# A change to a kernel

A Trainium2 kernel in raw Bass. Each change is traced through the code before it is run; then its result is given, and at the end why.

## The inputs

From the reference program:

~~~python
kernel_name = 'mk_decoder_postln_d1_seqx_r4_0bc2cd'
~~~

The reference program's inputs, by name, type and shape:

~~~text
x: float32 [32, 112, 256]
ctx_1024: float32 [32, 375, 256]
mask_BxS2_bf1: bool [32, 375]
L0_attn_W_in: float32 [256, 256]
L0_attn_Kx: float32 [128, 1, 3]
L0_attn_Kz: float32 [128, 1, 3]
L0_attn_W_xproj: float32 [32, 128]
L0_attn_W_dt: float32 [128, 16]
L0_attn_b_dt: float32 [128]
L0_attn_A_log: float32 [128, 8]
L0_attn_D: float32 [128]
L0_attn_W_out: float32 [256, 256]
L0_xattn_Wq: float32 [256, 1024]
L0_xattn_Wk: float32 [256, 1024]
L0_xattn_Wv: float32 [256, 1024]
L0_xattn_Wo: float32 [1024, 256]
L0_xattn_inv_temp: float32 [16]
L0_ffn_Wr: float32 [256, 8]
L0_ffn_br: float32 [8]
L0_ffn_W1: float32 [8, 256, 1024]
L0_ffn_b1: float32 [8, 1024]
L0_ffn_W2: float32 [8, 1024, 256]
L0_ffn_b2: float32 [8, 256]
~~~

## The kernel

This version passes the check below. Parts that the changes do not touch are left out, as marked.

~~~python
from contextlib import ExitStack
import concourse.bass as bass
from concourse import mybir
F32 = mybir.dt.float32
BF16 = mybir.dt.bfloat16
I32 = mybir.dt.int32
U8 = mybir.dt.uint8
ALU = mybir.AluOpType
ACT = mybir.ActivationFunctionType
AX_X = mybir.AxisListType.X
B, T, C = 32, 112, 256
S2 = 375
# ... lines 13 to 20 left out
H, DH = 16, 64
INNERX = H * DH
PAIRS = H // 2
SC, NSC = 125, 3
TOPK = 32
# ... lines 26 to 40 left out
GONE = -3e38
# ... lines 42 to 44 left out
def wait_apart(eng, met, *waits):
    waits = [(sem, value if isinstance(value, int) else eng.to_reg(value)) for sem, value in waits]
# ... lines 47 to 52 left out
        def sb(name, shape, dt=F32):
            return ctx.enter_context(nc.sbuf_tensor(name, shape, dt))
# ... lines 55 to 67 left out
class Routing:
    def __init__(self, nc, ctx, xres, logits, xg):
        def sb(name, shape, dt=F32):
            return ctx.enter_context(nc.sbuf_tensor("r_" + name, shape, dt))
# ... lines 72 to 87 left out
        self.before = sb("before", [T, E, B])
# ... lines 89 to 116 left out
    def choose(self, dve, chunk):
        lo, hi = CHUNKS[chunk]
        nb = hi - lo
        def step(ins):
            self.step(dve, ins)
        def over_e(a):
            return a.unsqueeze(2).to_broadcast([T, nb, E])
        first_b = self.first[0:T, :].unsqueeze(1).to_broadcast([T, nb, E])
# ... lines 125 to 132 left out
        step(dve.tensor_tensor(tmp, tmp, first_b, ALU.mult))
        step(dve.tensor_reduce(where[0], tmp, AX_X, ALU.max))
        step(dve.tensor_tensor(pick[0], over_e(where[0]), first_b, ALU.is_equal))
        step(dve.scalar_tensor_tensor(rest, pick[0], GONE, lg, ALU.mult, ALU.add))
        step(dve.tensor_reduce(val[1], rest, AX_X, ALU.max))
        step(dve.tensor_tensor(tmp, rest, over_e(val[1]), ALU.is_equal))
        step(dve.tensor_tensor(tmp, tmp, first_b, ALU.mult))
        step(dve.tensor_reduce(where[1], tmp, AX_X, ALU.max))
        step(dve.tensor_tensor(pick[1], over_e(where[1]), first_b, ALU.is_equal))
        step(dve.tensor_tensor(self.sel[:, lo:hi, :], pick[0], pick[1], ALU.add))
# ... lines 143 to 155 left out
    def exps(self, act, chunk):
        lo, hi = CHUNKS[chunk]
        self.chosen(act, chunk, VAL_STEP)
        act.activation(self.gap[:, lo:hi], self.gap[:, lo:hi], ACT.Exp).then_inc(self.exp_done, 1)
    def rank_chunk(self, dve, chunk, bank):
        lo, hi = CHUNKS[chunk]
        nb = hi - lo
        be = nb * E
# ... lines 164 to 166 left out
        count, upto, before, rank = self.count[chunk], self.upto[chunk], self.before[:, :, lo:hi], self.rank[:, lo:hi, :]
# ... lines 168 to 170 left out
        step(dve.tensor_tensor_scan(upto[:].rearrange("p e b -> p (e b)"), self.reset[chunk][:].rearrange("p e b -> p (e b)"),
                                    count[:].rearrange("p e b -> p (e b)"), 0.0, ALU.mult, ALU.add))
        step(dve.tensor_tensor(before, upto[:], count[:], ALU.subtract))
        if chunk:
            size = CHUNKS[0][1] - CHUNKS[0][0]
            step(dve.tensor_tensor(before, before, self.upto[0][:, :, size - 1:size].to_broadcast([T, E, nb]), ALU.add))
        dve.tensor_tensor(rank, bank[0:T, 0:be].rearrange("p (b e) -> p b e", e=E), before.rearrange("p e b -> p b e"),
                          ALU.add).then_inc(self.count_read, 1)
        dve.wait_ge(self.count_read, chunk + 1)
        for c in range(2):
            step(dve.tensor_tensor(self.tmp[:, lo:hi, :], rank, self.pick[c][:, lo:hi, :], ALU.mult))
            step(dve.tensor_reduce(rankc[:, c, :], self.tmp[:, lo:hi, :], AX_X, ALU.add))
        step(dve.tensor_scalar(over, rankc, float(CAP), float(E * CAP), ALU.is_ge, ALU.mult))
        step(dve.tensor_scalar(slot_f, self.where[:, :, lo:hi], -float(CAP), float(E * CAP), ALU.mult, ALU.add))
        step(dve.tensor_tensor(slot_f, slot_f, rankc, ALU.add))
        step(dve.tensor_tensor(self.slot[:, :, lo:hi], slot_f, over, ALU.add))
        xres = self.xres
        dve.wait_ge(self.exp_done, chunk + 1)
        step(dve.tensor_scalar(self.den[:, lo:hi], self.gap[:, lo:hi], 1.0, None, ALU.add))
        step(dve.reciprocal(xres[:, lo:hi, GATE1], self.den[:, lo:hi]))
        step(dve.tensor_tensor(xres[:, lo:hi, GATE2], self.gap[:, lo:hi], xres[:, lo:hi, GATE1], ALU.mult))
# ... lines 192 to 197 left out
class AttentionInputs:
    LOADS = 16 * 9
    def __init__(self, nc, ctx):
        def sb(name, shape, dt=F32):
            return ctx.enter_context(nc.sbuf_tensor("x_" + name, shape, dt))
# ... lines 203 to 208 left out
        self.temp = sb("temp", [128, H])
        self.mask_u8 = sb("mask_u8", [B, S2], U8)
        self.pick = sb("pick", [128, B, T], BF16)
        self.ctx = [sb(f"ctx_sb{i}", [128, KC, S2]) for i in range(2)]
        self.loaded = ctx.enter_context(nc.semaphore("x_att_loaded"))
        self.ctx_loaded = [ctx.enter_context(nc.semaphore(f"x_ctx_loaded{i}")) for i in range(2)]
    def load(self, sp, ins):
# ... lines 216 to 220 left out
        sp.dma_start(self.temp[:], ins["inv_temp"].rearrange("(a h) -> a h", a=1).to_broadcast([128, H])).then_inc(self.loaded, 16)
# ... lines 222 to 226 left out
        src = ins["ctxT"].rearrange("b (k p) s -> b p k s", p=128)
        for b in range(2):
            sp.dma_start(self.ctx[b][:], src[b]).then_inc(self.ctx_loaded[b], 16)
def state_space_phase(nc, xres, ident_sb, att, ins, xT, x, W_inT, Kx, Kz, W_xprojT, W_dtT, b_dt, A_log, D, W_outT, rows_sel, ident, fin, xg):
    ctx = ExitStack()
    with ctx:
        def sb(name, shape, dt=F32):
            return ctx.enter_context(nc.sbuf_tensor("m_" + name, shape, dt))
# ... lines 235 to 299 left out
        def is_first(k, below=1):
            return isinstance(k, int) and k < below
        block = ctx.enter_context(nc.Block())
        @block.sync
        def _(sp):
            def load(k, q):
                xt_src = xT.rearrange("(k p) n -> p k n", p=128)
                x_src = x.rearrange("b t c -> t b c")
                if isinstance(k, int):
# ... lines 309 to 414 left out
        def _(act):
            def pad_copy(k):
# ... lines 417 to 419 left out
                for half in range(2):
                    act.activation(pad[:, half, :, 1:T + 1], h_ps[:, half, 0:GT].rearrange("p (b t) -> p b t", b=GB),
                                   ACT.Copy).then_inc(pad_done, 1)
# ... lines 423 to 428 left out
            def low_rank(k):
# ... lines 430 to 432 left out
                act.activation(bc[:], y_ps[0:BC_ROWS, 0:GT], ACT.Tanh, scale=bc_sign[:, 0:1]).then_inc(bc_done, 1)
                act.activation(dt_sb[DT_AT:DT_AT + RANK, :], y_ps[DT_AT:DT_AT + RANK, 0:GT], ACT.Copy).then_inc(dt_done, 1)
            def soft(k):
                act.wait_ge(dcap_done, k + 1)
                act.activation(dl[:, 1, :], dl[:, 0, :], ACT.Exp).then_inc(exp_done, 1)
                act.wait_ge(exp_done, k + 1)
                act.activation(dl[:, 2, :], dl[:, 1, :], ACT.Ln, bias=1.0).then_inc(log_done, 1)
            def decays(k, q):
# ... lines 441 to 443 left out
                for s in range(NSTATE):
                    last = act.activation(decay[q][:, s, :], dl[:, 0, :], ACT.Exp, scale=aneg[:, s:s + 1])
                last.then_inc(decay_done, 1)
            def y_copy(k):
# ... lines 448 to 450 left out
                act.activation(y[:], y_ps[:, 0:GT], ACT.Copy).then_inc(y_done, 1)
            def project(a):
# ... lines 453 to 456 left out
                act.activation(atmp[:, 0, :], atmp[:, 0, :], ACT.Exp, scale=-1.0).then_inc(a_step, 1)
                act.wait_ge(a_step, 2)
                act.activation(atmp[:, 0, :], atmp[:, 0, :], ACT.Ln, bias=1.0).then_inc(a_step, 1)
# ... lines 460 to 512 left out
        def _(dve):
            def convolve(k):
                for tap in range(TAPS):
                    for half in range(2):
                        src = pad[:, half, :, tap:tap + T]
                        dst = conv[:, half, :].rearrange("p (b t) -> p b t", b=GB)
                        w = taps[:, half, tap:tap + 1]
                        if tap == 0:
# ... lines 521 to 523 left out
                            dve.tensor_scalar(dst, src, w, None, ALU.mult).then_inc(taps_done, 1)
                        else:
                            dve.wait_ge(taps_done, k * 4 + (tap - 1) * 2 + half + 1)
                            dve.scalar_tensor_tensor(dst, src, w, dst, ALU.mult, ALU.add).then_inc(
                                taps_done if tap == 1 else conv_done, 1)
            def delta(k, part):
                if part == 0:
# ... lines 531 to 533 left out
                    dve.tensor_scalar(dl[:, 0, :], h_ps[:, 0, 0:GT], bdt[:, 0:1], SOFTPLUS_CAP, ALU.add, ALU.min).then_inc(dcap_done, 1)
                if part == 1:
                    dve.wait_ge(exp_done, k + 1)
                    dve.tensor_scalar(dl[:, 3, :], dl[:, 1, :], 1.0, -1.0, ALU.add, ALU.add).then_inc(um_done, 1)
# ... lines 538 to 540 left out
                if part == 3:
                    dve.wait_ge(dfix_done, k + 1)
                    dve.wait_ge(log_done, k + 1)
                    dve.tensor_tensor(dl[:, 3, :], dl[:, 2, :], dl[:, 3, :], ALU.add).then_inc(dsum_done, 1)
# ... lines 545 to 547 left out
            def norm(k, part):
                if part == 0:
# ... lines 550 to 552 left out
                    for h in range(2):
                        if isinstance(k, int):
# ... lines 555 to 557 left out
                        last = dve.tensor_tensor(summed[:, 2 * h:2 * h + 2, :], o_ps[:, h, :].rearrange("p (b c) -> p b c", b=2),
                                                 xr, ALU.add)
# ... lines 560 to 570 left out
                if part == 3:
                    dve.wait_ge(mv_done, k + 1)
                    dve.tensor_scalar(veps[:], mv[:, :, 1], LN_EPS, None, ALU.add).then_inc(veps_done, 1)
                if part == 4:
                    dve.wait_ge(rstd_done, k + 1)
                    for b in range(GB):
                        if isinstance(k, int):
# ... lines 578 to 580 left out
                        last = dve.tensor_scalar(xr, summed[:, b, :], mv[:, b, 0:1], rstd[:, b:b + 1], ALU.subtract, ALU.mult)
                    last.then_inc(norm_done, 1)
            def project(a):
# ... lines 584 to 597 left out
                dve.tensor_scalar(dskip[:], ident_sb[:], skip[:, 0:1], None, ALU.mult)
                dve.wait_ge(a_step, 3)
                dve.scalar_tensor_tensor(atmp[:, 1, :], alog[:], 0.0, atmp[:, 0, :], ALU.max, ALU.add).then_inc(set_done, 1)
                dve.wait_ge(set_done, 3)
                dve.tensor_scalar(aneg[:], atmp[:, 1, :], 1e-4, -1.0, ALU.add, ALU.mult).then_inc(ready, 1)
# ... lines 603 to 605 left out
            def step(a, nx):
                k, _, q = a
                for s in range(NSTATE):
# ... lines 609 to 611 left out
                    dve.tensor_tensor(drive[:, s, :], row_ps[:, s % ROW_BANKS, 0:GT], xz[q][:, 0, :], ALU.mult).then_inc(row_used, 1)
# ... lines 613 to 621 left out
                dve.scalar_tensor_tensor(drive[:], decay[q][:], 1.0, drive[:], ALU.subtract, ALU.mult).then_inc(drive_done, 1)
# ... lines 623 to 631 left out
                dve.tensor_tensor_scan(drive[:].rearrange("p s t -> p (s t)"), decay[q][:].rearrange("p s t -> p (s t)"),
                                       drive[:].rearrange("p s t -> p (s t)"), 0.0, ALU.mult, ALU.add).then_inc(scan_done, 1)
                if not is_first(k):
                    norm(k - 1, 3)
                if nx:
                    delta(nx[0], 1)
                    delta(nx[0], 2)
                for s in range(NSTATE):
                    dve.wait_ge(row_done, k * NR + NSTATE + s + 1)
                    if s == 0:
                        dve.wait_ge(scan_done, k + 1)
                    dve.tensor_tensor(drive[:, s, :], row_ps[:, (NSTATE + s) % ROW_BANKS, 0:GT], drive[:, s, :], ALU.mult).then_inc(row_used, 1)
                    if s == 4 and nx:
                        delta(nx[0], 3)
                    if s == 5 and nx:
                        delta(nx[0], 4)
                if not is_first(k):
                    norm(k - 1, 4)
            def finish(a):
                for part in range(5):
                    norm(a[0], part)
                dve.wait_ge(norm_done, GROUPS)
            run(dve, project, step, finish)
def attention_phase(nc, xres, logits, ident_sb, att, ctxT, routing, lower):
    ctx = ExitStack()
    with ctx:
        def sb(name, shape, dt=F32):
            return ctx.enter_context(nc.sbuf_tensor("x_" + name, shape, dt))
        def ps(name, shape, dt=F32):
            return ctx.enter_context(nc.psum_tensor("x_" + name, shape, dt))
        def sem(name):
            return ctx.enter_context(nc.semaphore("x_" + name))
        wq, wk, wv, wo, wr, br_sb, temp = att.wq, att.wk, att.wv, att.wo, att.wr, att.br, att.temp
        mask_u8, pick, ctx_sb = att.mask_u8, att.pick, att.ctx
        loaded, ctx_loaded, LOADS = att.loaded, att.ctx_loaded, att.LOADS
        mask_bias = sb("mask_bias", [128, S2], BF16)
        xT = sb("xT_att", [128, KC, T])
        qT = sb("qT", [128, PAIRS, T])
        kT = sb("kT", [128, PAIRS, S2])
# ... lines 671 to 677 stand in the diff
        kept = sb("kept", [T, 2, S2])
        total = sb("total", [T, H])
        rtotal = sb("rtotal", [T, H])
        pT = sb("pT", [SC, 2, NSC, T])
        o = sb("o", [T, 8, DH])
        oT = sb("oT", [128, PAIRS, T])
        out_sb = sb("out_sb", [T, C])
        lg_sb = sb("lg_sb", [T, E])
        summed = sb("summed_att", [T, C])
        stats = sb("stats_att", [T, 6])
        mv = sb("mv_att", [T, 2])
        veps = sb("veps_att", [T, 1])
        rstd = sb("rstd_att", [T, 1])
        neghalf = sb("neghalf_att", [T, 1])
        x_stage = sb("x_stage", [T, C])
        x2 = sb("x2", [T, C])
        x2T = sb("x2T", [128, KC, T])
        s_ps = ps("s_ps", [T, 2, 512])
        pT_ps = ps("pT_ps", [SC, 2, 512])
        o_ps = ps("o_ps", [T, 2, 512])
        w_ps = ps("w_ps", [128, 2, 512])
        masked = sem("masked")
        wq_done = sem("wq_done")
        half_done = sem("att_half_done")
        xT_done, xT_copied = sem("xT_done"), sem("xT_copied")
        kq_done, kq_copied = sem("kq_done"), sem("kq_copied")
        v_done, v_copied = sem("v_done"), sem("v_copied")
        s_done, s_copied, max_done, rep_done = sem("s_done"), sem("s_copied"), sem("max_done"), sem("rep_done")
        nmax_done, exp_done, kept_done, p_done = sem("nmax_done"), sem("exp_done"), sem("kept_done"), sem("p_done")
        pT_done, pT_copied, pv_done = sem("pT_done"), sem("pT_copied"), sem("pv_done")
        total_done, rtotal_done, o_done = sem("total_done"), sem("rtotal_done"), sem("o_done")
        oT_done, oT_copied, wo_done, out_copied = sem("oT_done"), sem("oT_copied"), sem("wo_done"), sem("out_copied")
        sum_done, stats_done, mv_done = sem("sum_done"), sem("stats_done_att"), sem("mv_done_att")
        veps_done, rstd_done, x2_done = sem("veps_done_att"), sem("rstd_done_att"), sem("x2_done")
        x2T_done, x2T_copied = sem("x2T_done"), sem("x2T_copied")
        stage_done, x2_kept = sem("stage_done"), sem("x2_kept")
        lg_done, lg_copied, lg_added = sem("lg_done"), sem("lg_copied"), sem("lg_added")
        scale = float(DH) ** -0.5
# ... lines 716 to 724 left out
        def is_routed(b):
            return isinstance(b[0], int) and b[0] == B - LAST
        block = ctx.enter_context(nc.Block())
        @block.sync
        def _(sp):
            src = ctxT.rearrange("b (k p) s -> b p k s", p=128)
            sp.dma_start(routing.lower[:], lower).then_inc(routing.lower_loaded, 16)
            with sp.Fori(0, B // 2 - 1) as i:
                for p in range(2):
                    sp.wait_ge(loaded, LOADS)
                    sp.wait_ge(v_done, (2 * i + p) * PAIRS + PAIRS)
                    sp.dma_start(ctx_sb[p][:], src[bass.ds(2 * i + p + 2, 1)].rearrange("b p k s -> p (b k) s")).then_inc(
                        ctx_loaded[p], 16)
        @block.tensor
        def _(pe):
# ... lines 740 to 745 left out
            def keys_queries(b, p):
# ... lines 747 to 751 left out
                for k in range(KC):
                    pe.matmul(w_ps[:, 0, 0:S2], wk[:, k, p * 128:(p + 1) * 128], ctx_sb[par][:, k, :],
# ... lines 754 to 766 left out
            def scores(b, p):
                n, _, _ = b
                for hh in range(2):
                    h = 2 * p + hh
                    at = slice(64 * hh, 64 * hh + 64)
                    pe.wait_ge(loaded, LOADS)
                    if not (isinstance(n, int) and n == 0 and h < 2):
                        pe.wait_ge(s_copied, n * H + (h - 1))
                    pe.matmul(s_ps[:, hh, 0:S2], pick[:, bass.ds(n, 1), :].rearrange("p b t -> p (b t)"), mask_bias[:],
                              start=True, stop=False)
                    if hh == 0:
                        pe.wait_ge(kq_copied, n * PAIRS + p + 1)
                    pe.matmul(s_ps[:, hh, 0:S2], qT[at, p, :], kT[at, p, :], start=False, stop=True).then_inc(s_done, 1)
            def prob_transpose(b, p, hh):
                n, _, _ = b
                h = 2 * p + hh
                pe.wait_ge(p_done, n * H + h + 1)
                if not (isinstance(n, int) and n == 0 and h < 2):
                    pe.wait_ge(pT_copied, n * H + (h - 1))
                for c in range(NSC):
                    mm = pe.transpose(pT_ps[:, hh, c * T:(c + 1) * T], prob[:, h % 4, c * SC:(c + 1) * SC], ident_sb[0:T, 0:T])
                mm.then_inc(pT_done, 1)
            def prob_values(b, p, hh):
                n, _, _ = b
                h = 2 * p + hh
                pe.wait_ge(pT_copied, n * H + h + 1)
# ... lines 793 to 800 left out
                if hh == 1:
                    mm.then_inc(pv_done, 1)
            def out_transpose(b, half):
                n, _, _ = b
                pe.wait_ge(o_done, n * 2 + half + 1)
                for q in range(4):
                    mm = pe.transpose(w_ps[:, 1, q * T:(q + 1) * T], o[:, 2 * q:2 * q + 2, :].rearrange("p h d -> p (h d)"),
                                      ident_sb[0:T, 0:T])
                mm.then_inc(oT_done, 1)
            def out_project(b):
                n, _, _ = b
                pe.wait_ge(oT_copied, n * 2 + 2)
                for p in range(PAIRS):
                    mm = pe.matmul(w_ps[0:T, 1, 0:C], oT[:, p, :], wo[:, p, :], start=(p == 0), stop=(p == PAIRS - 1))
                mm.then_inc(wo_done, 1)
            def x2_transpose(b):
                n, _, _ = b
                pe.wait_ge(x2_done, n + 1)
                for k in range(KC):
                    mm = pe.transpose(w_ps[:, 1, k * T:(k + 1) * T], x2[:, k * 128:(k + 1) * 128], ident_sb[0:T, 0:T])
                mm.then_inc(x2T_done, 1)
            def router(b):
                n, _, _ = b
                pe.wait_ge(x2T_copied, n + 1)
                for k in range(KC):
                    mm = pe.matmul(w_ps[0:T, 1, 0:E], x2T[:, k, :], wr[:, k, :], start=(k == 0), stop=(k == KC - 1))
                mm.then_inc(lg_done, 1)
            def before(b):
                return (b[0] - 1, None, None)
            def lead_in(b):
                pe.wait_ge(loaded, LOADS)
                x_transpose(b)
                pe.wait_ge(wq_done, 1)
                pe.wait_ge(masked, 2)
                for p in range(PAIRS):
                    keys_queries(b, p)
                    if p > 1:
                        values(b, p - 2)
# ... lines 839 to 854 stand in the diff
                        out_project(before(b))
                    if j == 7 and has_prev:
                        pe.wait_ge(oT_copied, b[0] * 2 + 1)
                        router(before(b))
                    if j or has_prev:
                        prob_transpose(prev, p, 0)
                    if j < 2:
                        if j == 0:
                            pe.wait_ge(xT_copied, b[0] + 2)
                        values(b, PAIRS - 2 + j)
                    elif has_next:
                        if j == 2 and has_prev:
                            pe.wait_ge(out_copied, b[0])
                        if j == 4 and is_routed(b):
                            pe.wait_ge(routing.count_read, 1)
                        if j == 6 and has_prev:
                            pe.wait_ge(x2T_copied, b[0])
                        if j == 7:
                            pe.wait_ge(oT_copied, b[0] * 2 + 1)
                        if j == 7 and has_prev:
                            pe.wait_ge(lg_copied, b[0])
                        values(nb, j - 2)
                    if j or has_prev:
                        prob_transpose(prev, p, 1)
                    if j or has_prev:
                        prob_values(prev, p, 0)
                    copied = b[0] * PAIRS + PAIRS - 1 + j
                    if j == 1 and has_prev:
                        pe.wait_ge(v_copied, copied)
                        out_transpose(before(b), 1)
                    if j == 3 and is_routed(b):
                        pe.wait_ge(v_copied, copied)
                        routing.counts(pe, 0, w_ps[:, 1, :])
                    if j == 5 and has_prev:
                        if has_next:
                            pe.wait_ge(v_copied, copied)
                        else:
                            pe.wait_ge(out_copied, b[0])
# ... lines 893 to 899 left out
                    if j == PAIRS - 1 and has_next:
                        pe.wait_ge(v_copied, copied)
                        x_transpose((nb[0] + 1, None, None))
# ... lines 903 to 907 left out
                prob_values(b, PAIRS - 1, 1)
                pe.wait_ge(lg_copied, b[0])
                out_transpose(b, 1)
                out_project(b)
                pe.wait_ge(out_copied, b[0] + 1)
                x2_transpose(b)
                router(b)
            run(pe, batch, lead_in, lead_out)
        @block.scalar
        def _(act):
            def x_copy(n):
                act.wait_ge(xT_done, n + 1)
                act.wait_ge(kq_done, n * PAIRS)
                act.activation(xT[:].rearrange("p k t -> p (k t)"), w_ps[:, 1, 0:KC * T], ACT.Copy).then_inc(xT_copied, 1)
            def keys_queries(b, p):
                n, _, _ = b
                act.wait_ge(kq_done, n * PAIRS + p + 1)
                if not (isinstance(n, int) and n == 0):
                    act.wait_ge(s_done, (n - 1) * H + 2 * p + 2)
                act.activation(kT[:, p, :], w_ps[:, 0, 0:S2], ACT.Copy)
                act.activation(qT[:, p, :], w_ps[:, 0, 384:384 + T], ACT.Copy).then_inc(kq_copied, 1)
            def values(b, p):
                n, _, _ = b
                act.wait_ge(v_done, n * PAIRS + p + 1)
                if not (isinstance(n, int) and n == 0):
                    act.wait_ge(pv_done, (n - 1) * PAIRS + p + 1)
                act.activation(v[:, :, 2 * p:2 * p + 2, 0:DH],
                               w_ps[0:SC, 1, 0:NSC * 128].rearrange("p (c h d) -> p c h d", c=NSC, h=2),
                               ACT.Copy).then_inc(v_copied, 1)
            def prob_copy(b, p, hh):
                n, _, _ = b
                h = 2 * p + hh
                act.wait_ge(pT_done, n * H + h + 1)
                if not (isinstance(n, int) and n == 0 and p == 0):
                    act.wait_ge(pv_done, n * PAIRS + p)
                act.activation(pT[:, hh, :, :].rearrange("p c t -> p (c t)"), pT_ps[:, hh, 0:NSC * T], ACT.Copy).then_inc(pT_copied, 1)
            def score_copy(b, p, hh):
# ... lines 945 to 960 stand in the diff
                act.wait_ge(oT_done, n * 2 + half + 1)
                if not (isinstance(n, int) and n == 0):
                    act.wait_ge(wo_done, n)
                act.activation(oT[:, 4 * half:4 * half + 4, :].rearrange("p q t -> p (q t)"), w_ps[:, 1, 0:4 * T],
                               ACT.Copy).then_inc(oT_copied, 1)
            def project_copy(b):
                n, _, _ = b
                act.wait_ge(wo_done, n + 1)
                act.activation(out_sb[:], w_ps[0:T, 1, 0:C], ACT.Copy).then_inc(out_copied, 1)
            def logit_copy(b):
                n, _, _ = b
                act.wait_ge(lg_done, n + 1)
                act.activation(lg_sb[:], w_ps[0:T, 1, 0:E], ACT.Copy).then_inc(lg_copied, 1)
            def x2_copy(b):
                n, _, _ = b
                act.wait_ge(x2T_done, n + 1)
                act.activation(x2T[:].rearrange("p k t -> p (k t)"), w_ps[:, 1, 0:KC * T], ACT.Copy).then_inc(x2T_copied, 1)
            def before(b):
                return (b[0] - 1, None, None)
            def lead_in(b):
                x_copy(0)
                for p in range(PAIRS):
                    keys_queries(b, p)
# ... lines 984 to 1000 stand in the diff
                        project_copy(before(b))
                    if j == 7 and has_prev:
# ... lines 1003 to 1012 stand in the diff
                        values(nb, j - 2)
                    if j or has_prev:
                        prob_copy(prev, p, 1)
                    if j == 2 and is_routed(b):
                        routing.exps(act, 0)
                    if j == 1 and has_prev:
                        out_copy(before(b), 1)
                    if j == 5 and has_prev:
                        x2_copy(before(b))
                    if j == 6:
                        out_copy(b, 0)
                    if j == PAIRS - 1 and has_next:
                        x_copy(nb[0] + 1)
            def lead_out(b):
                prob_copy(b, PAIRS - 1, 0)
                prob_copy(b, PAIRS - 1, 1)
                out_copy(b, 1)
                project_copy(b)
                x2_copy(b)
                logit_copy(b)
            run(act, batch, lead_in, lead_out)
        @block.gpsimd
        def _(pool):
            pool.memset(neghalf[:], -0.5).then_inc(half_done, 1)
            pool.wait_ge(half_done, 1)
            def stage(n):
                pool.wait_ge(half_done, 1)
                pool.wait_ge(xT_done, n)
                pool.tensor_copy(x_stage[:], xres[:, bass.ds(n, 1), 0:C].rearrange("p b c -> p (b c)")).then_inc(stage_done, 1)
            def lead_in(b):
                stage(0)
                stage(1)
                routing.pool_tables(pool)
            def keep(n):
                pool.wait_ge(half_done, 1)
                pool.wait_ge(x2_done, n + 1)
                pool.tensor_copy(xres[:, bass.ds(n, 1), 0:C].rearrange("p b c -> p (b c)"), x2[:]).then_inc(x2_kept, 1)
            def norm(n):
                pool.wait_ge(veps_done, n + 1)
                pool.tensor_tensor(rstd[:], veps[:], neghalf[:], ALU.pow).then_inc(rstd_done, 1)
            def keep_mask(b, p, hh):
                n, _, _ = b
                waits = [(max_done, n * 64 + p * 8 + 6 + hh + 1)]
# ... lines 1056 to 1062 stand in the diff
                h = 2 * p + hh
                pool.wait_ge(kept_done, n * H + h + 1)
                pool.wait_ge(exp_done, n * H + h + 1)
                pool.tensor_tensor(prob[:, h % 4, :], prob[:, h % 4, :], kept[:, hh, :], ALU.mult).then_inc(p_done, 1)
            def max_negate(b, j, hh):
                n, _, _ = b
                h = 2 * j + hh
                if not (isinstance(n, int) and n == 0 and h < 4):
                    pool.wait_ge(exp_done, n * H + (h - 3))
                wait_apart(pool, half_done, (max_done, n * 64 + j * 8 + hh + 1))
                pool.tensor_scalar(nmax[:, h % 4:h % 4 + 1], top[:, j % 2, hh, 0:1], -scale, 0.0, ALU.mult, ALU.add).then_inc(
                    nmax_done, 1)
            def before(b):
                return (b[0] - 1, None, None)
            def batch(b, nb, has_prev, has_next):
                n = b[0]
                for j in range(PAIRS):
                    prev, p = (b, j - 1) if j else (before(b), PAIRS - 1)
                    if j or has_prev:
                        keep_mask(prev, p, 0)
                    max_negate(b, j, 0)
                    max_negate(b, j, 1)
                    if j or has_prev:
                        keep_probs(prev, p, 0)
                        keep_mask(prev, p, 1)
                        keep_probs(prev, p, 1)
                    if j == 4 and has_prev:
                        norm(n - 1)
                    if j == 5 and has_next:
                        stage(n + 2)
                    if j == 6 and has_prev:
                        keep(n - 1)
                    if isinstance(n, int) and n >= B - LAST:
                        if n == B - LAST and j == 5:
                            pool.wait_ge(routing.slots_done, 1)
                            pool.wait_ge(x2_kept, CHUNKS[0][1])
                        at = (n - (B - LAST)) * PAIRS + j - 5
                        if 0 <= at < CHUNKS[0][1]:
                            for c in range(2):
                                routing.send(pool, at, c)
            def lead_out(b):
                for hh in range(2):
                    keep_mask(b, PAIRS - 1, hh)
                    keep_probs(b, PAIRS - 1, hh)
                norm(b[0])
                keep(b[0])
            run(pool, batch, lead_in, lead_out)
        @block.vector
        def _(dve):
            def half_out(b, half, part):
                n, _, _ = b
                hs = slice(8 * half, 8 * half + 8)
                m = n * 2 + half + 1
                o_half = o_ps[:, :, 0:4 * (DH + 1)].rearrange("p k (h d) -> p k h d", d=DH + 1)
                if part == 0:
                    dve.wait_ge(pv_done, n * PAIRS + 4 * half + 4)
                    dve.scalar_tensor_tensor(total[:, hs].rearrange("p (k h) -> p k h", k=2),
                                             full_sum[:, hs].rearrange("p (k h) -> p k h", k=2), 1e-8, o_half[:, :, :, DH],
                                             ALU.mult, ALU.add).then_inc(total_done, 1)
# ... lines 1122 to 1124 left out
                if part == 2:
                    dve.wait_ge(rtotal_done, m)
                    dve.wait_ge(oT_done, m - 1)
                    dve.tensor_tensor(o[:].rearrange("p (k h) d -> p k h d", k=2), o_half[:, :, :, 0:DH],
                                      rtotal[:, hs].rearrange("p (k h) -> p k h", k=2).unsqueeze(3).to_broadcast([T, 2, 4, DH]),
                                      ALU.mult).then_inc(o_done, 1)
            def residual(b, part):
                n, _, _ = b
                xr = xres[:, bass.ds(n, 1), 0:C].rearrange("p b c -> p (b c)")
                if part == 0:
                    dve.wait_ge(out_copied, n + 1)
                    dve.tensor_tensor(summed[:], out_sb[:], xr, ALU.add).then_inc(sum_done, 1)
                if part == 1:
                    dve.wait_ge(sum_done, n + 1)
                    dve.bn_stats(stats[:], summed[:]).then_inc(stats_done, 1)
                if part == 2:
                    dve.wait_ge(wq_done, 1)
                    dve.wait_ge(stats_done, n + 1)
                    dve.bn_aggr(mv[:], stats[:]).then_inc(mv_done, 1)
                if part == 3:
                    dve.wait_ge(mv_done, n + 1)
                    dve.tensor_scalar(veps[:], mv[:, 1:2], LN_EPS, None, ALU.add).then_inc(veps_done, 1)
                if part == 4:
                    dve.wait_ge(rstd_done, n + 1)
                    dve.tensor_scalar(x2[:], summed[:], mv[:, 0:1], rstd[:, 0:1], ALU.subtract, ALU.mult).then_inc(x2_done, 1)
            def logit_add(b):
                n, _, _ = b
                dve.wait_ge(lg_copied, n + 1)
                dve.tensor_tensor(logits[:, bass.ds(n, 1), :].rearrange("p b e -> p (b e)"), lg_sb[:], br_sb[:], ALU.add).then_inc(
                    lg_added, 1)
            def before(b):
                return (b[0] - 1, None, None)
            def lead_in(b):
                dve.memset(v[:, :, :, DH:DH + 1], 1.0)
                dve.memset(mask_bias[:], 0.0).then_inc(masked, 1)
                dve.wait_ge(masked, 1)
                dve.wait_ge(loaded, LOADS)
                dve.tensor_scalar(mask_bias[0:B, :], mask_u8[:], 1.0, 1e30, ALU.subtract, ALU.mult).then_inc(masked, 1)
                for k in range(KC):
                    w = wq[:, k, :].rearrange("p (h d) -> p h d", h=H)
                    last = dve.tensor_tensor(w, w, temp[:].unsqueeze(2).to_broadcast([128, H, DH]), ALU.mult)
                last.then_inc(wq_done, 1)
                routing.dve_tables(dve)
            def batch(b, nb, has_prev, has_next):
                n = b[0]
                for j in range(PAIRS):
                    if is_routed(b) and j == 1:
                        routing.choose(dve, 0)
                    if is_routed(b) and j == 4:
                        routing.rank_chunk(dve, 0, w_ps[:, 1, :])
# ... lines 1175 to 1181 stand in the diff
                                wait_apart(dve, wq_done, (rep_done, n * 48 + j * 6 + 2 * (r - 1) + hh + 1))
                            dve.max(top[:, j % 2, hh, 8 * r:8 * r + 8], src).then_inc(max_done, 1)
                        if j == 1 and has_prev and r < 3:
                            half_out(before(b), 1, r)
                        if j == 5 and r < 3:
                            half_out(b, 0, r)
                        if j == 7 and has_prev and r == 3:
                            logit_add(before(b))
                        if r == TOPK // 8 - 1:
# ... lines 1191 to 1197 stand in the diff
                            residual(before(b), r)
                        if j == 4 and has_prev and r == 0:
                            residual(before(b), 3)
                        if j == 5 and has_prev and r == 0:
                            residual(before(b), 4)
            def lead_out(b):
                for part in range(3):
                    half_out(b, 1, part)
                for part in range(5):
                    residual(b, part)
                logit_add(b)
            run(dve, batch, lead_in, lead_out)
            dve.wait_ge(x2_kept, B)
            dve.wait_ge(lg_added, B)
def expert_phase(nc, routing, ident_sb, W1, b1T, W2, b2, fin, xg):
    ctx = ExitStack()
    with ctx:
        def sb(name, shape, dt=F32):
            return ctx.enter_context(nc.sbuf_tensor("e_" + name, shape, dt))
        def ps(name, shape, dt=F32):
            return ctx.enter_context(nc.psum_tensor("e_" + name, shape, dt))
        def sem(name):
            return ctx.enter_context(nc.semaphore("e_" + name))
        w1 = [sb(f"w1_{i}", [128, KC, HID]) for i in range(2)]
        w2 = [sb(f"w2_{i}", [128, HM, C]) for i in range(2)]
        b1_sb = [sb(f"b1_{i}", [128, HM]) for i in range(2)]
        b2_sb = sb("b2_sb", [128, E, C])
        rows = [sb(f"rows{i}", [128, NT, CX]) for i in range(2)]
        rowsT = [sb(f"rowsT{i}", [128, KC, CAP]) for i in range(2)]
        hT = sb("hT", [128, HM, CAP])
        ysum = sb("ysum_e", [128, 2, C])
        yrow = [sb(f"yrow{i}", [128, NT, C]) for i in range(2)]
        is_first = [sb(f"is_first{i}", [128, NT]) for i in range(2)]
        is_second = [sb(f"is_second{i}", [128, NT]) for i in range(2)]
        part_w = [sb(f"part_w{i}", [128, 2, NT]) for i in range(2)]
        weight = [sb(f"weight{i}", [128, NT]) for i in range(2)]
        target = [sb(f"target{i}", [128, NT], I32) for i in range(2)]
        t_ps = ps("t_ps", [128, 2, 512])
        h_ps = ps("h_ps_e", [128, 4, 512])
# ... lines 1237 to 1286 left out
        def _(pe):
            pe.wait_ge(consts, 16)
            routing.counts(pe, 1, t_ps[:, 0, :])
            def turn(p, e, i):
                pe.wait_ge(rows_loaded[p], 16 * (i + 1))
                q = 0
                for k in range(KC):
                    for t in range(NT):
                        if q % 4 == 0:
                            n = e * TB + q // 4
                            if isinstance(n, int) and n < 2:
# ... lines 1298 to 1304 left out
            def expert(p, e, i, last):
                pe.wait_ge(e_loaded[p], 48 * (i + 1))
                pe.wait_ge(rt_copied, (e + 1) * TB)
                for m in range(HM):
                    for half in range(2):
                        n = e * 16 + 2 * m + half
                        if not (isinstance(n, int) and n < 4):
# ... lines 1312 to 1318 left out
                for t in range(NT):
                    n = e * NT + t
                    if not (isinstance(n, int) and n < 2):
# ... lines 1322 to 1336 left out
        def _(act):
            routing.exps(act, 1)
            def turn(p, e):
                q = 0
                done = 0
                while q < KC * NT:
                    k = min(4, KC * NT - q)
                    act.wait_ge(rt_done, e * TB + done + 1)
                    if done == 0 and not (isinstance(e, int) and e < 2):
                        act.wait_ge(h_done, (e - 1) * 16)
                    flat = rowsT[p][:].rearrange("p k n -> p (k n)")
                    act.activation(flat[:, q * 128:(q + k) * 128], t_ps[:, done % 2, 0:k * 128], ACT.Copy).then_inc(rt_copied, 1)
                    q += k
                    done += 1
            def expert(p, e, last):
                for m in range(HM):
                    for half in range(2):
# ... lines 1354 to 1356 left out
                        act.activation(hT[:, m, half * HALF:(half + 1) * HALF], h_ps[:, (2 * m + half) % 4, 0:HALF], ACT.Gelu,
                                       bias=b1_sb[p][:, m:m + 1]).then_inc(h_copied, 1)
# ... lines 1359 to 1367 left out
        def _(dve):
            routing.choose(dve, 1)
            routing.rank_chunk(dve, 1, t_ps[:, 0, :])
            def fates(p, e, i):
                gates = [rows[p][:, :, at] for at in (GATE1, GATE2)]
                if isinstance(e, int):
# ... lines 1374 to 1379 left out
                dve.tensor_scalar(is_second[p][:], is_first[p][:], -1.0, 1.0, ALU.mult, ALU.add)
                dve.tensor_tensor(part_w[p][:, 0, :], is_first[p][:], gates[0], ALU.mult).then_inc(fate_done, 1)
                dve.wait_ge(fate_done, 3 * e + 2)
                if not isinstance(i, int) or i > 0:
                    dve.wait_ge(y_sent[p], 16 * NT * i)
                dve.scalar_tensor_tensor(target[p][:], is_second[p][:], float(N), rows[p][:, :, TOKEN], ALU.mult, ALU.add)
                dve.tensor_tensor(part_w[p][:, 1, :], is_second[p][:], gates[1], ALU.mult).then_inc(fate_done, 1)
                dve.wait_ge(fate_done, 3 * e + 3)
                dve.tensor_tensor(weight[p][:], part_w[p][:, 0, :], part_w[p][:, 1, :], ALU.add).then_inc(weight_done, 1)
            def expert(p, e, i):
                fates(p, e, i)
                for t in range(NT):
                    dve.wait_ge(y_done, e * NT + t + 1)
                    if not (isinstance(e, int) and e == 0 and t < 2):
                        dve.wait_ge(y_scaled, e * NT + (t - 1))
                    dve.tensor_tensor(ysum[:, (p * NT + t) % 2, :], y_ps[:, (p * NT + t) % 2, 0:C], b2_of(e), ALU.add).then_inc(y_added, 1)
                    if t == 0:
                        dve.wait_ge(weight_done, e + 1)
                        if not isinstance(i, int) or i > 0:
                            dve.wait_ge(y_sent[p], 16 * NT * i)
                    dve.wait_ge(y_added, e * NT + t + 1)
                    dve.tensor_scalar(yrow[p][:, t, :], ysum[:, (p * NT + t) % 2, :], weight[p][:, t:t + 1], None, ALU.mult).then_inc(y_scaled, 1)
            def b2_of(e):
                if isinstance(e, int):
# ... lines 1404 to 1410 left out
def final_phase(nc, xres, fin, out):
    ctx = ExitStack()
    with ctx:
        def sb(name, shape, dt=F32):
            return ctx.enter_context(nc.sbuf_tensor("f_" + name, shape, dt))
# ... lines 1416 to 1440 left out
        def _(pool):
# ... lines 1442 to 1446 left out
            for g in range(GROUPS):
                pool.wait_ge(loaded[g], 32)
                pool.tensor_tensor(part[:, g, 0], part[:, g, 0], part[:, g, 1], ALU.add).then_inc(add1_done, 1)
# ... lines 1450 to 1454 left out
        def _(act):
            for g in range(GROUPS):
                act.wait_ge(shift_done, g + 1)
                for b in range(GB):
                    last = act.activation(part[:, g, 0, b, :], part[:, g, 0, b, :], ACT.Identity, scale=rstd[:, g, b:b + 1],
                                          bias=shift[:, g, b:b + 1])
                last.then_inc(norm_done, 1)
        @block.vector
        def _(dve):
            def residual(g):
                dve.wait_ge(add1_done, g + 1)
                dve.tensor_tensor(part[:, g, 0], part[:, g, 0], xres[:, g * GB:(g + 1) * GB, 0:C], ALU.add).then_inc(add2_done, 1)
            def shifts(g):
                dve.wait_ge(rstd_done, g + 1)
                dve.scalar_tensor_tensor(shift[:, g], mv[:, g, :, 0], -1.0, rstd[:, g], ALU.mult, ALU.mult).then_inc(shift_done, 1)
            residual(0)
            for g in range(GROUPS):
# ... lines 1472 to 1484 left out
                dve.tensor_scalar(veps[:, g], mv[:, g, :, 1], LN_EPS, None, ALU.add).then_inc(veps_done, 1)
            shifts(GROUPS - 2)
            shifts(GROUPS - 1)
def kernel(**inputs):
# ... lines 1489 to 1533 left out
    for name, value in arrays.items():
        value = np.ascontiguousarray(value)
        feeds[f"in_{name}"] = value
        ins[name] = nc.dram_tensor(f"in_{name}", value.shape, mybir.dt.from_np(value.dtype), kind="ExternalInput").ap()
# ... lines 1538 to 1541 left out
~~~

## The check

Each version is built for the chip and then run in the instruction-level simulator with its race detector on. The run must end, and the outputs must be finite and agree with the reference within bounds. A version can fail by a data race, a semaphore race, a deadlock, NaN or inf, wrong values, a read of memory that it has not written, or a refusal by the build. The simulator fills memory that was never written with NaN and refuses most reads of bytes that still belong to an earlier tile.

## Change 1, to the kernel above

~~~diff
--- before.py
+++ after.py
@@ -671,7 +671,7 @@
         v = sb("v", [SC, NSC, H, DH + 1])
         work = sb("work", [T, 2, S2])
         top = sb("top", [T, 2, 2, TOPK])
-        s_sb = sb("s_sb", [T, 4, S2])
+        s_sb = sb("s_sb", [T, 8, S2])
         prob = sb("prob", [T, 4, S2])
         nmax = sb("nmax", [T, 4])
         full_sum = sb("full_sum", [T, H])
@@ -839,16 +839,17 @@
                 pe.wait_ge(v_copied, PAIRS - 2)
                 x_transpose((1, 0, 1))
                 scores(b, 0)
+                scores(b, 1)
             def batch(b, nb, has_prev, has_next):
                 for j in range(PAIRS):
                     prev, p = (b, j - 1) if j else (before(b), PAIRS - 1)
                     prev2, p2 = (b, j - 2) if j > 1 else (before(b), PAIRS - 2 + j)
                     if j > 1 or has_prev:
                         prob_values(prev2, p2, 1)
-                    if j < PAIRS - 1:
-                        scores(b, j + 1)
+                    if j < PAIRS - 2:
+                        scores(b, j + 2)
                     elif has_next:
-                        scores(nb, 0)
+                        scores(nb, j - (PAIRS - 2))
                     if has_next:
                         keys_queries(nb, j)
                     if j == 2 and has_prev:
@@ -945,16 +946,16 @@
                 n, _, _ = b
                 h = 2 * p + hh
                 act.wait_ge(s_done, n * H + h + 1)
-                if not (isinstance(n, int) and n == 0 and h < 4):
-                    act.wait_ge(kept_done, n * H + (h - 3))
-                act.activation(s_sb[:, h % 4, :], s_ps[:, hh, 0:S2], ACT.Copy).then_inc(s_copied, 1)
+                if not (isinstance(n, int) and n == 0 and h < 8):
+                    act.wait_ge(kept_done, n * H + (h - 7))
+                act.activation(s_sb[:, h % 8, :], s_ps[:, hh, 0:S2], ACT.Copy).then_inc(s_copied, 1)
             def exps(b, p, hh):
                 n, _, _ = b
                 h = 2 * p + hh
                 act.wait_ge(nmax_done, n * H + h + 1)
                 if not (isinstance(n, int) and n == 0 and h < 4):
                     act.wait_ge(pT_done, n * H + (h - 3))
-                act.activation(prob[:, h % 4, :], s_sb[:, h % 4, :], ACT.Exp, bias=nmax[:, h % 4:h % 4 + 1], scale=scale,
+                act.activation(prob[:, h % 4, :], s_sb[:, h % 8, :], ACT.Exp, bias=nmax[:, h % 4:h % 4 + 1], scale=scale,
                                accum_out=full_sum[:, h:h + 1]).then_inc(exp_done, 1)
             def out_copy(b, half):
                 n, _, _ = b
@@ -984,17 +985,18 @@
                     if p > 1:
                         values(b, p - 2)
                 x_copy(1)
-                score_copy(b, 0, 0)
-                score_copy(b, 0, 1)
+                for p in range(2):
+                    score_copy(b, p, 0)
+                    score_copy(b, p, 1)
             def batch(b, nb, has_prev, has_next):
                 for j in range(PAIRS):
                     prev, p = (b, j - 1) if j else (before(b), PAIRS - 1)
                     exps(b, j, 0)
                     exps(b, j, 1)
-                    if j < PAIRS - 1:
-                        score_copy(b, j + 1, 0)
+                    if j < PAIRS - 2:
+                        score_copy(b, j + 2, 0)
                     elif has_next:
-                        score_copy(nb, 0, 0)
+                        score_copy(nb, j - (PAIRS - 2), 0)
                     if has_next:
                         keys_queries(nb, j)
                     if j == 2 and has_prev:
@@ -1003,10 +1005,10 @@
                         logit_copy(before(b))
                     if j or has_prev:
                         prob_copy(prev, p, 0)
-                    if j < PAIRS - 1:
-                        score_copy(b, j + 1, 1)
+                    if j < PAIRS - 2:
+                        score_copy(b, j + 2, 1)
                     elif has_next:
-                        score_copy(nb, 0, 1)
+                        score_copy(nb, j - (PAIRS - 2), 1)
                     if j < 2:
                         values(b, PAIRS - 2 + j)
                     elif has_next:
@@ -1056,7 +1058,7 @@
                 if not (isinstance(n, int) and n == 0 and p == 0):
                     waits.append((p_done, n * H + (2 * p + hh - 1)))
                 wait_apart(pool, half_done, *waits)
-                pool.tensor_scalar(kept[:, hh, :], s_sb[:, (2 * p + hh) % 4, :], top[:, p % 2, hh, TOPK - 1:TOPK], None,
+                pool.tensor_scalar(kept[:, hh, :], s_sb[:, (2 * p + hh) % 8, :], top[:, p % 2, hh, TOPK - 1:TOPK], None,
                                    ALU.is_ge).then_inc(kept_done, 1)
             def keep_probs(b, p, hh):
                 n, _, _ = b
@@ -1175,7 +1177,7 @@
                     for r in range(TOPK // 8):
                         for hh in range(2):
                             h = 2 * j + hh
-                            src = s_sb[:, h % 4, :] if r == 0 else work[:, hh, :]
+                            src = s_sb[:, h % 8, :] if r == 0 else work[:, hh, :]
                             if r == 0:
                                 wait_apart(dve, wq_done, (s_copied, n * H + h + 1))
                             else:
@@ -1191,7 +1193,7 @@
                             break
                         for hh in range(2):
                             h = 2 * j + hh
-                            src = s_sb[:, h % 4, :] if r == 0 else work[:, hh, :]
+                            src = s_sb[:, h % 8, :] if r == 0 else work[:, hh, :]
                             wait_apart(dve, wq_done, (max_done, n * 64 + j * 8 + 2 * r + hh + 1))
                             dve.match_replace(work[:, hh, :], top[:, j % 2, hh, 8 * r:8 * r + 8], src, GONE).then_inc(rep_done, 1)
                         if j == 3 and has_prev:
~~~

### Trace

**Step 1. The diff, hunk by hunk.**
- Allocation: `s_sb` goes from `[T, 4, S2]` to `[T, 8, S2]` fp32.
- PE: `scores(b, 1)` joins the lead-in. In `batch`, `scores(b, j + 2)` replaces `scores(b, j + 1)`, and `scores(nb, 0)` and `scores(nb, 1)` fall at j = 6, 7. Touches `s_ps` banks, `s_copied`, `kq_copied`, `s_done`.
- ACT `score_copy`: slot `h % 8`, wait `kept_done` at `h - 7` instead of `h - 3`. `exps` reads slot `h % 8`.
- ACT lead-in copies pairs 0 and 1; `batch` copies pair j + 2 in both halves.
- Pool `keep_mask`: reads slot `(2p + hh) % 8`.
- DVE `max` and `match_replace`: round 0 reads slot `h % 8`. Their waits are not changed.

**Step 2. Space.** Growth is 4 * 375 * 4 = 6000 bytes per partition. Visible attention buffers: kT 12000, v 12480, s_sb 12000, prob 6000, qT and oT 3584 each, work and kept 3000 each, pT 2688, o 2048, about 7 KiB of others, near 67 KiB together. Weights, ctx and pick add about 46 KiB, xres at 33 rows of little over 256 floats about 33 KiB. Routing tables are partly left out, but a chunk's nb * E columns fit one 512-float bank, so each is small. The sum stays tens of KiB under the roughly 208 KiB usable. No refusal is visible.

**Step 3. Is an `s_sb` slot overwritten too early?** Head h reuses the slot of head h - 8. `kept_done >= n*H + (h - 7)` means head h - 8 has been masked by Pool. For n = 0, h = 8 the value is 1, head 0. For n = 1, h = 0 it is 16 - 7 = 9, head 8 of batch 0, which is slot 0. Since H = 16 is a multiple of 8, slots line up across batches. Pool's mask waits for the last-round `max_done` of that head, which follows DVE's round 0 reads. The ACT `exps` read of head h - 8, two iterations earlier, is closed by semaphores: Pool's `keep_probs` of that head waits for its `exp_done`, and ACT's `exps` of the current trip waits for a later `nmax_done` from Pool before this `score_copy`. `s_sb` is safe.

**Step 4. `s_ps` banks and first trips.** PE lead-in: `scores(b, 1)` has h = 2, waits `s_copied >= 1`, and h = 3 waits 2. ACT's lead-in supplies both from `score_copy(b, 0, 0)` and `(0, 1)` before it asks for `s_done >= 3`. The reused bank hh was last read for head h - 2, and the count h - 1 covers exactly that. Batch trip j = 0: `scores(b, 2)`, h = 4, waits 3, supplied by the lead-in copy of head 2. Middle trip j = 3: pair 5, h = 10, waits 9, meaning head 8, copied in ACT trip 2. Banks are guarded by count.

**Step 5. Can the earlier `scores(nb, ...)` starve or read stale keys?** At j = 6, `scores(nb, 0)` waits `kq_copied >= (n+1)*8 + 1`; PE issued `keys_queries(nb, 0)` at j = 0. At j = 7 pair 1 was issued at j = 1. ACT overwrites kT and qT of pair p only after `s_done >= (n-1)*H + 2p + 2`, which is that pair's own scores in the old batch. Those are issued earlier than before. For the last batch `has_next` is false, and PE and ACT both skip trips 6 and 7, so counts agree. ACT's kept wait in trip j is for pair j - 2, masked in Pool's trip j - 1, before the `nmax` that ACT's `exps(b, j, ...)` already needed. No cycle shows.

**Step 6. What else did the old `kept_done` wait order?** The old chain was: `keep_mask` of head h - 4, then `kept_done`, then `score_copy` of head h, then `s_copied`, then DVE `max` of head h. DVE's only wait for the round 0 `max` is `wait_apart(dve, wq_done, (s_copied, n * H + h + 1))`. DVE writes `top[:, j % 2, hh, 8 * r:8 * r + 8]`, a buffer with two pair slots, still unchanged. Pool reads `top[:, p % 2, hh, 0:1]` in `max_negate` and `top[:, p % 2, hh, TOPK - 1:TOPK]` in `keep_mask`. The question is whether both reads are still ordered before the rewrite by pair p + 2.

**Step 7. Column 0.** Batch 0, pair 2, round 0 writes columns 0 to 7 of slot 0. `s_copied >= 5` comes from `score_copy(b, 2, 0)` in ACT trip 0, which follows `exps(b, 0, 0)` and `exps(b, 0, 1)`. Those waited for `nmax_done` 1 and 2, so the `max_negate` reads of pair 0 are finished. This read is closed.

**Step 8. Column 31.** Batch 0, pair 2, hh = 0, round 3 writes columns 24 to 31 of slot 0. Pool's `keep_mask(b, 0, 0)` reads column 31 of the same slot in Pool trip 1 and then raises `kept_done` to 1. What DVE has waited for by then:
- `s_copied` 5 and 6. In `score_copy`, h = 4 and 5 with n = 0 satisfy `h < 8`, so no `kept_done` wait is made. Earlier ACT work in trip 0 waited for `nmax_done` 1 and 2 and for PE counts. Pool emits both `nmax` in its trip 0, before `keep_mask(b, 0, 0)`.
- PE's path: `scores(b, 2)` waits `s_copied` 3 and 4, `kq_copied`, `loaded`. The first `prob_transpose` of pair 0, whose `p_done` would imply the mask, is in PE trip 1, after those scores.
- `rep_done` and `max_done` are DVE's own increments.
- `half_out(before(b), 1, r)` and the residual parts need `has_prev`, false here; `half_out(b, 0, r)` comes only at j = 5; `choose` and `rank_chunk` belong to the routed batch.

No path from Pool's column 31 read to DVE's column 31 write remains. Before the change, h = 4 waited `kept_done >= 1` and h = 5 waited 2, closing exactly this pair.

**Step 9. Does it recur later?** In a steady trip, pair q is copied in ACT trip q - 2 with a wait for head 2q - 8, pair q - 4. The `top` slot's former reader is pair q - 2, masked in Pool trip q - 1. Even the waits in `half_out(b, 0, 0)` at j = 5, `pv_done` for pair 3, come after that trip's round 0 writes and cover one reuse at best. Most trips lack the order. The Trainium skill's overview says engines run in parallel and synchronise only through semaphores, so time distance is no guard.

**Step 10. The other four-slot and two-slot buffers.** `prob` keeps its `pT_done` wait, `nmax` its `exp_done` wait, `kept` its `p_done` wait, `work` is DVE only. None depended on the moved count.

**Step 11. Forecast.** The score staging itself is sound, but `top` loses its write-after-read protection. In practice DVE needs all of pair 1's rounds before pair 2, so values may well come out right; the race detector looks for an order and finds none between `keep_mask(b, 0, 0)` and pair 2's round 3 `max`. That pair is met in batch 0. A data race is the expected first failure.

Verdict before the run: it fails with a data race (chance of passing: 5 in 100).

### Result

The version failed with a data race.

~~~text
RaceCondition: Single-core race (core 0)
WRITE(x_top) without proper synchronization with prior op READ(x_top) which is Pool instruction #63, but this WRITE is only synchronized with Pool instructions through #62.
Prior Instruction I-6450 :  PL TensorScalarPtr wait:S[x_max_done]>=7 out=[dt.float32@x_kept_set:[[750, 112], [1, 375]]] in=[dt.float32@x_s_sb_set:[[3000, 112], [1, 375]], dt.float32@x_top_set+31:[[128, 112], [1, 1]]] op0=AluOpType.is_ge reverse0=False op1=AluOpType.bypass reverse1=False apply_transpose=False is_tensor_scalar_addr=False is_scalar_tensor_tensor=False is_tensor_tensor_scan=False negate_second_output=False  update:S[x_kept_done]++1
Current Instruction I-8460 : DVE Max wait:S[x_rep_done]>=17 out=[dt.float32@x_top_set+24:[[128, 112], [1, 8]]] in=[dt.float32@x_work_set:[[750, 112], [1, 375]]]  update:S[x_max_done]++1
~~~

## Trying a fix

Step 8 found this fault: Pool #63 (I-6450) reads `x_top_set+31`, and DVE `Max` I-8460 writes from `+24` having waited only on `x_rep_done` 17. The last-round `max` must itself wait for `kept_done` of head h - 4; this spares the deeper `s_sb` staging.

~~~diff
--- before.py
+++ after.py
@@ -1182,4 +1182,6 @@
                                 wait_apart(dve, wq_done, (s_copied, n * H + h + 1))
                             else:
+                                if r == TOPK // 8 - 1 and not (isinstance(n, int) and n == 0 and h < 4):
+                                    wait_apart(dve, wq_done, (kept_done, n * H + (h - 3)))
                                 wait_apart(dve, wq_done, (rep_done, n * 48 + j * 6 + 2 * (r - 1) + hh + 1))
                             dve.max(top[:, j % 2, hh, 8 * r:8 * r + 8], src).then_inc(max_done, 1)
~~~

Head h waits for n * H + h - 3, the mask of head h - 4; head 4 waits for 1, and head 0 of batch 1 for 13. Pool masks pair j - 2 in trip j - 1, before anything it needs from DVE's trip j, so no cycle shows. Round 0 stays ordered through `nmax_done`, ACT and `s_copied`. A second order lost with the old wait, or a limit in the left-out lines, remains the risk. A pass is likely. Chance of passing: 87 in 100.

The patched version passed the check.

The pass confirms that the `kept_done` wait closes the race; the patched version was not run on a chip. It cures the fault and keeps the eight-slot staging, but DVE's last round still waits for the mask two pairs back. "waited only on `x_rep_done` 17" describes I-8460 alone: DVE had waited for `s_copied` 5 and 6 too. "must itself wait" is too strong: a wait before round 0 would also serve.

## Why change 1 failed

The rule, that engines are ordered only through semaphores, is in the Trainium skill's "Trainium Architecture — The Big Picture". Before the change, the `kept_done` wait in `score_copy`, passed on by `s_copied`, kept DVE's `max` behind Pool's threshold read. A chip is exposed too: a late Pool could read pair 2's threshold. How often that would happen was not measured.

The trace in hindsight. The forecast was right. Step 8 decided it and named the very pair of accesses; step 6 had found the lost chain, and step 7 rightly closed column 0.

Step 2 rested on left-out declarations for the weights, `xres` and the routing tables. The patched version allocates the same buffers as the failing one, and its pass settles that the space suffices. The pass also supports steps 3 to 5 on `s_sb`, `s_ps` and progress in the simulator, and step 7, since the patch adds no wait ahead of pair 2's round 0 in batch 0.

To carry over. When a buffer gets more slots and its reuse wait is relaxed to match, list every other buffer that the old wait ordered through later semaphores; here `top`, still two slots deep, had relied on the `kept_done` wait of `s_sb`.
